# A change to a kernel

A Trainium2 kernel in raw Bass. Each change is traced through the code before it is run; then its result is given, and at the end why.

## The inputs

The reference program's inputs, by name, type and shape:

~~~text
x: float32 [6250, 96]
src: int32 [200000]
dst: int32 [200000]
edge_attr_17: float32 [200000, 17]
edge_attr_32: float32 [200000, 32]
L0_gnn_W: float32 [96, 96]
L0_gnn_b: float32 [96]
L1_gnn_mW1: float32 [128, 96]
L1_gnn_mb1: float32 [96]
L1_gnn_mW2: float32 [96, 96]
L1_gnn_mb2: float32 [96]
L1_gnn_gW1: float32 [128, 96]
L1_gnn_gb1: float32 [96]
L1_gnn_gW2: float32 [96, 1]
L1_gnn_gb2: float32 [1]
L1_gnn_uW1: float32 [192, 96]
L1_gnn_ub1: float32 [96]
L1_gnn_uW2: float32 [96, 96]
L1_gnn_ub2: float32 [96]
L1_gnn_ln_g: float32 [96]
L1_gnn_ln_b: float32 [96]
L2_gnn_W1: float32 [96, 17]
L2_gnn_b1: float32 [96]
L2_gnn_W2: float32 [96, 96]
L2_gnn_b2: float32 [96]
L2_gnn_Ws: float32 [96, 96]
L2_gnn_bs: float32 [96]
L2_gnn_Wn: float32 [96, 96]
L2_gnn_bn: float32 [96]
L3_gnn_W_in: float32 [96, 96]
L3_gnn_b_in: float32 [96]
L3_gnn_gcn_W: float32 [3, 96, 96]
L3_gnn_gcn_b: float32 [3, 96]
L3_gnn_W_out: float32 [96, 96]
L3_gnn_b_out: float32 [96]
~~~

## The kernel

This version passes the check below. Parts that the changes do not touch are left out, as marked.

~~~python
import numpy as np
import concourse.bass as bass
from concourse import mybir
# ... lines 4 to 9 stand in the diff
SP, PE, DVE, POOL, ACTE = (mybir.EngineType.SP, mybir.EngineType.PE, mybir.EngineType.DVE,
                           mybir.EngineType.Pool, mybir.EngineType.Activation)
P = 128
N, D, E = 6250, 96, 200000
EA, EB = 32, 17
NB = -(-N // P)
NP = NB * P
FULL = N // P
REST = N - FULL * P
SC = 16
COLS = -(-(-(-E // P)) // SC) * SC
LAST = E - (P - 1) * COLS
PADDED = COLS * P
ROWS = PADDED + P
assert 0 < LAST <= COLS and LAST % SC == 0
G = 4
GPI = 6
# ... lines 27 to 33 stand in the diff
class Signal:
    def __init__(self, ctx, nc, name):
        self.sem = ctx.enter_context(nc.semaphore(name))
        self.n = 0
def chain(eng, sig, ins):
    ins.then_inc(sig.sem, 1)
    sig.n += 1
    eng.wait_ge(sig.sem, sig.n)
def turns(eng, stages):
    def place(i, s, lag):
        q = i * GPI + (s - lag)
        if isinstance(i, int) and not 0 <= q < Q:
            return None
        return q, i if s >= lag else i - 1, (s - lag) % GPI
    def turn(i):
        for s in range(GPI):
            for work, *lags in stages:
                places = [place(i, s, lag) for lag in lags]
                if len(places) > 1 and any(places):
                    work(*places)
                elif places[0]:
                    work(*places[0])
    turn(0)
    with eng.Fori(1, Q // GPI) as i:
        turn(i)
    turn(Q // GPI)
    turn(Q // GPI + 1)
def wait_past(eng, sem, base, q):
    if isinstance(q, int) and q <= 0:
        return
    eng.wait_ge(sem, base + q)
def graph_kernel(nc, x_in, src_in, dst_in, e17, e32, w):
    out_h = w["out"]
    top = ExitStack()
    with top:
        def sem(name):
            return Signal(top, nc, name)
        def sbuf(name, shape, dt=F32, ctx=top):
            return ctx.enter_context(nc.sbuf_tensor(name, shape, dt))
        pairs_h = nc.dram_tensor("sorted_pairs", (ROWS, 2), I32, kind="Internal").ap()
        attr_a_h = nc.dram_tensor("sorted_attr_32", (ROWS, EA), F32, kind="Internal").ap()
        attr_b_h = nc.dram_tensor("sorted_attr_17", (ROWS, EB), F32, kind="Internal").ap()
        tab_h = nc.dram_tensor("node_rows", (NP, D), F32, kind="Internal").ap()
        tab2_h = nc.dram_tensor("node_rows_wide", (NP, 2 * D), F32, kind="Internal").ap()
# ... lines 78 to 90 left out
        iota = sbuf("iota", [P, P])
        ident = sbuf("ident", [P, P])
        s_sum = sbuf("s_sum", [P, NB])
        s_var = sbuf("s_var", [P, NB])
# ... lines 95 to 102 stand in the diff
        half_gb2 = sbuf("half_gb2", [P, 1])
        u1x = sbuf("u1x", [D, D])
        u1a = sbuf("u1a", [D, D])
# ... lines 106 to 109 left out
        w17 = sbuf("w17", [KB, D])
# ... lines 111 to 119 left out
        made = sem("made")
        vec = sem("vec")
# ... lines 122 to 125 left out
        columns = sem("columns")
# ... lines 127 to 130 left out
        copied = sem("copied")
# ... lines 132 to 148 left out
        idx_ready = [sem(f"idx_ready{k}") for k in range(GPI)]
        attr_ready = [sem(f"attr_ready{k}") for k in range(GPI)]
        gather_go = sem("gather_go")
        passed_t = sem("passed_t")
        passed_v = sem("passed_v")
        gathered = [sem(f"gathered{k}") for k in range(GPI)]
# ... lines 155 to 159 left out
        attrT = sem("attrT")
        attrT_kept = sem("attrT_kept")
        edge_mm = sem("edge_mm")
        edge_used = sem("edge_used")
        edge_act = sem("edge_act")
# ... lines 165 to 168 left out
        def dyn(start, n):
            return bass.ds(start, n)
        sort_ctx = ExitStack()
        with sort_ctx:
            def tmp(name, shape, dt=F32):
                return sbuf(name, shape, dt, sort_ctx)
            dst_i = tmp("dst_i", [P, COLS], I32)
            src_i = tmp("src_i", [P, COLS], I32)
            pairs = tmp("pairs", [P, COLS, 2], I32)
            next_i = tmp("next_i", [P, 1], I32)
            next_f = tmp("next_f", [P, 1])
# ... lines 180 to 185 stand in the diff
            pos = tmp("pos", [P, COLS])
            count = tmp("count", [P, NB])
            before = tmp("before", [P, P])
# ... lines 189 to 206 left out
            HC = SC // 2
            st_a = tmp("st_a", [P, 2, HC, EA])
            st_b = tmp("st_b", [P, 2, HC, EB])
# ... lines 210 to 217 stand in the diff
            ps_ctx = sort_ctx.enter_context(nc.psum_tensor("ps_sort", [P, 8, 512], F32))
            ps = ps_ctx
            with nc.Block("sort") as block:
                @block.sync
                def _(sp):
                    sp.wait_ge(vec.sem, 3)
                    for t, a in ((dst_i, dst_in), (src_i, src_in)):
                        lanes = a[0:(P - 1) * COLS].rearrange("(p j) -> p j", j=COLS)
                        last = a[(P - 1) * COLS:E].rearrange("(p j) -> p j", p=1)
                        sp.dma_start(t[0:96, :], lanes[0:96, :]).then_inc(loaded.sem, 16)
                        sp.dma_start(t[96:P - 1, :], lanes[96:P - 1, :]).then_inc(loaded.sem, 16)
                        sp.dma_start(t[P - 1:P, 0:LAST], last).then_inc(loaded.sem, 16)
                        if t is dst_i:
                            sp.dma_start(next_i[0:P - 2, :], lanes[1:P - 1, 0:1], allow_slow_non_contiguous=True).then_inc(loaded.sem, 16)
                            sp.dma_start(next_i[P - 2:P - 1, :], last[:, 0:1]).then_inc(loaded.sem, 16)
                    sp.wait_ge(rest.sem, 2)
                    sp.dma_start(pairs_h[PADDED:ROWS, :], no_pair[:, :]).then_inc(tails.sem, 16)
                    sp.dma_start(attr_a_h[PADDED:ROWS, :], zeros[:, 0:EA]).then_inc(tails.sem, 16)
                    sp.dma_start(attr_b_h[PADDED:ROWS, :], zeros[:, 0:EB]).then_inc(tails.sem, 16)
                    sp.wait_ge(tails.sem, 48)
                @block.scalar
                def _(a):
                    a.wait_ge(vec.sem, 5)
                    loads = [
# ... lines 242 to 251 stand in the diff
                        (u1x[:, :], w["L1_gnn_uW1"][0:D, :]), (u1a[:, :], w["L1_gnn_uW1"][D:2 * D, :]),
                        (ub1[:, :], w["L1_gnn_ub1"]),
                        (u2[0:D, :], w["L1_gnn_uW2"]), (u2[D:D + 1, :], w["L1_gnn_ub2"]),
                        (lng[:, :], w["L1_gnn_ln_g"].to_broadcast([P, D])),
                        (lnb[:, :], w["L1_gnn_ln_b"].to_broadcast([P, D])),
                        (w17[0:EB, :], w["L2_gnn_W1"]), (w17[EB:KB, :], w["L2_gnn_b1"]),
                        (w2w[0:D, :], w["L2_gnn_W2"]), (w2w[D:D + 1, :], w["L2_gnn_b2"]),
                        (wsT[0:D, :], w["L2_gnn_Ws"]), (wsT[D:D + 1, :], w["L2_gnn_bs"]),
                        (bn_row[D:D + 1, :], w["L2_gnn_bn"]), (wnT[:, :], w["L2_gnn_Wn"]),
                        (winT[0:D, :], w["L3_gnn_W_in"]), (winT[D:D + 1, :], w["L3_gnn_b_in"]),
                        (gcnT[:, :, :], w["L3_gnn_gcn_W"]),
# ... lines 263 to 268 stand in the diff
                    stored.n = 16 * len(loads)
                @block.gpsimd
                def _(g):
                    g.iota(iota[:, :], [[1, P]], base=0, channel_multiplier=0,
                           allow_small_or_imprecise_dtypes=True).then_inc(made.sem, 1)
                    g.iota(tile_no[:, :], [[1, T]], base=0, channel_multiplier=0,
                           allow_small_or_imprecise_dtypes=True).then_inc(made.sem, 1)
                    g.iota(row_f[:, :], [[P, T]], base=0, channel_multiplier=0,
                           allow_small_or_imprecise_dtypes=True).then_inc(made.sem, 1)
                    g.memset(ident[:, :], 0.0).then_inc(made.sem, 1)
                    g.memset(ones_p[:, :], 1.0).then_inc(made.sem, 1)
                    g.memset(before[:, :], 1.0).then_inc(made.sem, 1)
                    g.wait_ge(made.sem, 6)
                    g.affine_select(out=ident[:, :], in_=ident[:, :], compare_op=ALU.not_equal, fill=1.0,
                                    base=0, pattern=[[-1, P]], channel_multiplier=1).then_inc(made.sem, 1)
                    g.affine_select(out=before[:, :], in_=before[:, :], compare_op=ALU.is_gt, fill=0.0,
                                    base=0, pattern=[[1, P]], channel_multiplier=-1).then_inc(made.sem, 1)
                    g.memset(block_w[:, :], float(P)).then_inc(made.sem, 1)
                MADE = 9
                @block.vector
                def _(v):
                    chain(v, vec, v.memset(dst_i[:, :], NP - 1))
                    chain(v, vec, v.memset(src_i[:, :], 0))
                    chain(v, vec, v.memset(next_i[:, :], NP - 1))
                    chain(v, vec, v.memset(x[:, FULL:NB, :], 0.0))
                    chain(v, vec, v.memset(w0[:, D:D + 1], 0.0))
                    chain(v, rest, v.memset(zeros[:, :], 0.0))
                    chain(v, vec, v.memset(no_pair[:, 0:1], 0))
                    v.memset(no_pair[:, 1:2], 2 * NP).then_inc(rest.sem, 1)
                    chain(v, vec, v.memset(w0[D:D + 1, D:D + 1], 1.0))
                    chain(v, vec, v.memset(ones_c[:, :], 1.0))
                    chain(v, vec, v.memset(st_a[:, :, :, :], 0.0))
                    chain(v, vec, v.memset(st_b[:, :, :, :], 0.0))
# ... lines 302 to 307 stand in the diff
                    chain(v, vec, v.tensor_copy(pairs[:, :, 1], dst_i[:, :]))
                    chain(v, vec, v.tensor_tensor(mask[:, 0:COLS - 1], blk_f[:, 0:COLS - 1], blk_f[:, 1:COLS],
                                                  ALU.is_gt))
                    chain(v, vec, v.tensor_tensor(mask[:, COLS - 1:COLS], blk_f[:, COLS - 1:COLS], next_f[:, :],
                                                  ALU.is_gt))
                    chain(v, vec, v.reduce_sum(bad[:, :], mask[:, :], AX.X))
# ... lines 314 to 320 stand in the diff
                    v.wait_ge(vec.sem, vec.n)
                    chain(v, counted, v.tensor_copy(bad[:, :], bad[:, :]))
# ... lines 323 to 356 left out
                def _(pe):
                    pe.wait_ge(made.sem, MADE)
# ... lines 359 to 364 left out
                    for c in range(4):
                        last = pe.matmul(ps[:, 2 + c, 0:PC], block_w[:, :], tile_no[:, c * PC:(c + 1) * PC],
                                         start=True, stop=True)
                    last.then_inc(columns.sem, 1)
                    pe.wait_ge(columns.sem, 2)
                    for c in range(4):
# ... lines 371 to 383 stand in the diff
                        skip_runtime_bounds_check_because="a count of at most one")[1][0] == 1
                def both(eng, body):
# ... lines 386 to 391 left out
                def _(sp):
                    def load(i, k, last):
# ... lines 394 to 396 left out
                        for st, rows, flat in ((st_a, a_rows, e32), (st_b, b_rows, e17)):
                            sp.dma_start(st[0:96, k], rows[0:96, dyn(col, HC), :]).then_inc(stage_in[k].sem, 16)
                            sp.dma_start(st[96:P - 1, k],
                                         rows[96:P - 1, dyn(col, HC), :]).then_inc(stage_in[k].sem, 16)
                            if last:
                                sp.dma_start(st[P - 1:P, k].rearrange("p j c -> p (j c)"),
                                             flat[dyn(col + (P - 1) * COLS, HC), :]
                                             .rearrange("(o j) c -> o (j c)", o=1)).then_inc(stage_in[k].sem, 16)
                            else:
                                sp.sem_inc(stage_in[k].sem, 16)
# ... lines 407 to 415 left out
                    with sp.Else():
                        sp.dma_start(pairs_h[0:PADDED, :].rearrange("(p j) c -> p (j c)", j=COLS),
# ... lines 418 to 420 left out
                def _(a):
                    with a.If(is_unsorted(ACTE)):
                        a.sem_inc(copied.sem, 16 * COPIES)
                    with a.Else():
                        for to, of, c in ((attr_a_h, e32, EA), (attr_b_h, e17, EB)):
                            a.dma_start(to[0:E, :].rearrange("(p j) c -> p (j c)", p=1600),
# ... lines 427 to 433 stand in the diff
                        n0 = n_if = vec.n
                        with v.Fori(0, NB) as b:
                            v.tensor_scalar(mask[:, :], blk_f[:, :], iota[:, dyn(b, 1)], None,
                                            ALU.is_equal).then_inc(vec.sem, 1)
                            v.wait_ge(vec.sem, n0 + b * 3 + 1)
                            v.tensor_tensor_scan(rank[:, :], ones_c[:, :], mask[:, :], offs[:, dyn(b, 1)],
                                                 ALU.mult, ALU.add).then_inc(vec.sem, 1)
                            v.wait_ge(vec.sem, n0 + b * 3 + 2)
                            v.sem_inc(passed_v.sem, 1)
                            v.copy_predicated(pos[:, :], mask[:, :].bitcast(I32), rank[:, :]).then_inc(vec.sem, 1)
# ... lines 444 to 447 left out
                        chain(v, vec, v.tensor_copy(blk_i[:, :], pos[:, :]))
                        def body(i, k):
                            cols = dyn(i * SC + k * HC, HC)
# ... lines 451 to 453 left out
                            v.tensor_copy(pos_ring[:, k, :], blk_i[:, cols]).then_inc(placed.sem, 1)
                        both(v, body)
                    with v.Else():
                        v.sem_inc(vec.sem, vec.n - n_if)
                @block.gpsimd
                def _(g):
                    with g.If(is_unsorted(POOL)):
                        def body(i, k):
                            g.wait_ge(placed.sem, i * 2 + k + 1)
                            g.wait_ge(stage_in[k].sem, (i + 1) * 96)
                            g.sem_inc(scatter_go.sem, 1)
                            for j in range(HC):
                                for a, (to, of) in enumerate(((pairs_h, pair_ring), (attr_a_h, st_a),
                                                              (attr_b_h, st_b))):
                                    g.indirect_dma_start(
                                        out=to, out_offset=bass.IndirectOffsetOnAxis(ap=pos_ring[:, k, j:j + 1], axis=0),
                                        in_=of[:, k, j, :], in_offset=None).then_inc(scattered[k][a].sem, 16)
# ... lines 471 to 474 left out
                    with g.Else():
                        g.sem_inc(scatter_go.sem, 1)
        hT = sbuf("hT", [D + 1, NP])
# ... lines 478 to 482 left out
        with nc.Block("ones") as block:
            @block.gpsimd
            def _(g):
                g.memset(hT[D:D + 1, :], 1.0).then_inc(made.sem, 1)
                g.memset(uT[D:D + 1, :], 1.0).then_inc(made.sem, 1)
# ... lines 488 to 516 left out
        def norm_relu(table):
            with nc.Block() as block, nc.sbuf_tensor(nc_name("sq"), [P, NB, D], F32) as sq:
# ... lines 519 to 523 left out
                def _(g):
                    g.memset(accT[:, :], 0.0).then_inc(made.sem, 1)
# ... lines 526 to 536 left out
        def transpose_nodes(src, dstT):
            with nc.psum_tensor(nc_name("psT"), [P, 2, 4, P], F32) as ps, nc.Block() as block:
# ... lines 539 to 541 left out
                def _(pe):
                    for s in range(GS):
                        pe.wait_ge(turned_kept.sem, s + k0)
                        for j in range(GB):
                            last = pe.transpose(ps[0:D, j // 4, j % 4, :],
                                                src[:, s * GB + j, :],
                                                ident[:, :])
                        last.then_inc(turned.sem, 1)
                @block.scalar
                def _(a):
                    with a.Fori(0, GS) as s:
                        a.wait_ge(turned.sem, s + (t0 + 1))
                        a.activation(dstT[0:D, dyn(s * (GB * P), GB * P)], flat[0:D, 0:GB * P],
# ... lines 555 to 557 left out
        def node_product(terms, width, reader, use_scalar=False, extra=None):
            per = 1 if width > P else 4
            banks = -(-GB // (2 if width > P else 4))
            pitch = 512 // (2 if width > P else 4)
            with nc.psum_tensor(nc_name("psN"), [P, banks * 512 // pitch, pitch], F32) as ps, \
                    nc.Block() as block:
                p0, k0 = product.n, product_kept.n
                @block.tensor
                def _(pe):
                    for s in range(GS):
                        pe.wait_ge(product_kept.sem, s + k0)
                        for j in range(GB):
                            for n, (rowsT, k, wt) in enumerate(terms):
                                last = pe.matmul(ps[:, j, 0:width], rowsT[0:k, (s * GB + j) * P:(s * GB + j + 1) * P], wt,
                                                 start=(n == 0), stop=(n == len(terms) - 1))
                        last.then_inc(product.sem, 1)
                reader(block, ps, p0)
                if extra:
                    extra(block)
                product.n += GS
                product_kept.n += GS
        def edge_pass(kind, table, width, first=False):
            recs = kind != "copy"
            ctx = ExitStack()
            with ctx:
                def tmp(name, shape, dt=F32):
                    return sbuf(nc_name(name), shape, dt, ctx)
                def psum(name, shape):
                    return ctx.enter_context(nc.psum_tensor(nc_name(name), shape, F32))
                gw = width + 1 if first else width
                M = D + 1 if (first or kind == "gated") else D
                rows = tmp("rows", [P, GPI, G, gw])
# ... lines 590 to 602 stand in the diff
                    gate = tmp("gate", [P, 3, G])
                if kind == "filter":
                    ps_t = psum("ps_t", [P, 2, 512])
                    ps_e = psum("ps_e", [P, 2, 512])
                    ps_w = psum("ps_w", [P, 2, G, P])
                    aT = tmp("aT", [KB, 2, 512])
                    hid = tmp("hid", [D + 1, 2, 512])
                    msg = tmp("msg", [P, 3, G, D])
                base = {s: s.n for s in (idx_ready + attr_ready + gathered + [gather_go, fields, src_kept, hot, summed, added,
                                                                attrT, attrT_kept, edge_mm, edge_used, edge_act,
                                                                edge_mm2, logits, gate_ready, gate1])}
                rows_used = summed if kind == "copy" else edge_used
                block = ctx.enter_context(nc.Block())
                def past(eng, sig, q):
# ... lines 617 to 622 stand in the diff
                            skip_runtime_bounds_check_because="clamped to the last tile's row")[1]
                    def load(q, turn, r):
                        past(sp, rows_used, q - (GPI - 1))
                        if first:
                            past(sp, src_kept, q - (GPI - 1))
                            for j, row in enumerate(rows_of(q)):
                                sp.dma_start(idx_ring[:, r, j, :], pairs_h[dyn(row, P), :])\
                                    .then_inc(idx_ready[r].sem, 16)
                        else:
                            sp.dma_start(idx_ring[:, r, :, 0], src_all[:, dyn(q * G, G)])\
# ... lines 633 to 647 stand in the diff
                        g.wait_ge(made.sem, made.n + 1)
                        g.memset(hid[D:D + 1, :, :], 1.0).then_inc(made.sem, 1)
                    def gather(q, turn, r):
                        g.wait_ge(idx_ready[r].sem, base[idx_ready[r]] + (turn + 1) * (16 * (G if first else 1)))
                        g.sem_inc(gather_go.sem, 1)
                        for j in range(G):
                            idx = idx_ring[:, r, j, 0:1]
                            g.indirect_dma_start(
# ... lines 656 to 662 stand in the diff
                    if with_adds:
                        qa, _, ra = with_adds
                        cols = nc.values_load_multi_w_load_instructions(
                            tile_col[0:1, dyn(qa * G, G)], [DVE], min_val=0, max_val=(NB - 1) * P,
                            skip_runtime_bounds_check_because="columns of the blocks, at most the last block's")[1]
                        past(v, summed, qa + 1)
                    if with_hots:
                        q, turn, r = with_hots
                        if first:
                            v.wait_ge(idx_ready[r].sem, base[idx_ready[r]] + (turn + 1) * (16 * G))
                            cs = dyn(q * G, G)
                            v.tensor_tensor(lane_all[:, cs], idx_ring[:, r, :, 1], tile_node[:, cs],
                                            ALU.subtract).then_inc(fields.sem, 1)
                            past(v, fields, q + 1)
                        if kind == "gated":
                            past(v, gate_ready, q + 1)
                            v.tensor_scalar(gate[:, r % 3, :], th[:, r % 3, :], 1.0, None,
                                            ALU.add).then_inc(gate1.sem, 1)
                            past(v, gate1, q + 1)
                        past(v, summed, q - 1)
                    for j in range(G):
                        if with_hots:
                            lane = lane_all[:, dyn(q * G + j, 1)]
                            if kind == "gated":
                                last = v.tensor_scalar(hots[:, r % 2, j, :], iota[:, :], lane,
                                                       gate[:, r % 3, j:j + 1], ALU.is_equal, ALU.mult)
                            else:
                                last = v.tensor_scalar(hots[:, r % 2, j, :], iota[:, :], lane, None, ALU.is_equal)
                            if j == G - 1:
                                last.then_inc(hot.sem, 1)
                        if with_adds:
                            past(v, added, qa * G + j)
                            acc = accT[0:M, dyn(cols[j], P)]
                            v.tensor_tensor(acc, acc, ps_sum[0:M, ra % 2, j, :], ALU.add).then_inc(added.sem, 1)
                def sum_targets(pe, q, turn, r, what):
                    past(pe, hot, q + 1)
                    past(pe, added, (q - 1) * G)
                    for j in range(G):
                        last = pe.matmul(ps_sum[0:M, r % 2, j, :], what(r, j), hots[:, r % 2, j, :],
                                         start=True, stop=True)
                    last.then_inc(summed.sem, 1)
                def transposes(pe, q, turn, r, kk):
                    pe.wait_ge(attr_ready[r].sem, base[attr_ready[r]] + (turn + 1) * (16 * G))
                    past(pe, attrT_kept, q - 1)
                    pe.sem_inc(passed_t.sem, 1)
                    for j in range(G):
                        last = pe.transpose(ps_t[0:kk, r % 2, j * P:(j + 1) * P], attr_ring[:, r, j, :],
                                            ident[:, :])
                    last.then_inc(attrT.sem, 1)
                def keep_attrT(a, q, turn, r, kk, free):
                    past(a, attrT, q + 1)
                    past(a, free, q - 1)
                    a.activation(aT[:, r % 2, :], ps_t[0:kk, r % 2, :], ACT.Copy).then_inc(attrT_kept.sem, 1)
                if kind == "copy":
                    @block.tensor
                    def _(pe):
                        def work(q, turn, r):
                            rows_in(pe, turn, r)
                            sum_targets(pe, q, turn, r, lambda r, j: rows[:, r, j, 0:M])
                        if first:
                            pe.wait_ge(made.sem, made.n)
                        turns(pe, [(work, 0)])
                    @block.vector
                    def _(v):
                        turns(v, [(lambda new, old: hots_and_adds(v, new, old), 0, 1)])
                    if first:
                        @block.scalar
                        def _(a):
                            def keep(q, turn, r):
                                a.wait_ge(idx_ready[r].sem, base[idx_ready[r]] + (turn + 1) * (16 * G))
                                a.activation(src_all[:, dyn(q * G, G)], idx_ring[:, r, :, 0],
                                             ACT.Copy).then_inc(src_kept.sem, 1)
                            turns(a, [(keep, 0)])
                if kind == "gated":
                    @block.tensor
                    def _(pe):
                        pe.wait_ge(made.sem, made.n)
                        def edge_part(q, turn, r):
                            past(pe, attrT_kept, q + 1)
# ... lines 742 to 750 stand in the diff
                    def _(a):
                        def gelu(q, turn, r):
                            past(a, edge_used, q + 1)
                            v4 = act_ring[:, r % 3, :, :, 0:D].rearrange("p j a d -> p (j a) d")
                            a.activation(v4, v4, ACT.Gelu).then_inc(edge_act.sem, 1)
                        def tanh(q, turn, r):
                            past(a, logits, q + 1)
# ... lines 758 to 766 stand in the diff
                            past(v, summed, q - 2)
                            for c in range(2):
                                last = v.tensor_tensor(
                                    act_ring[:, r % 3, 2 * c:2 * c + 2, :, 0:D].rearrange("p j a d -> p (j a) d"),
                                    ps_e[:, r % 2, c, 0:4 * D].rearrange("p (j d) -> p j d", d=D),
                                    rows[:, r, 2 * c:2 * c + 2, :].rearrange("p j (a d) -> p (j a) d", d=D), ALU.add)
                            last.then_inc(edge_used.sem, 1)
                        def dots(q, turn, r):
                            past(v, edge_act, q + 1)
                            for j in range(G):
                                last = v.tensor_tensor_reduce(out=act_ring[:, r % 3, j, 1, 0:D], in0=act_ring[:, r % 3, j, 1, 0:D],
# ... lines 778 to 784 stand in the diff
                        pe.wait_ge(made.sem, made.n)
                        def layer1(q, turn, r):
                            past(pe, attrT_kept, q + 1)
                            past(pe, edge_act, q - 1)
                            pe.matmul(ps_e[0:D, r % 2, :], w17[:, :], aT[:, r % 2, :], start=True,
                                      stop=True).then_inc(edge_mm.sem, 1)
                        def layer2(q, turn, r):
                            past(pe, edge_act, q + 1)
                            past(pe, edge_used, q - 1)
                            for j in range(G):
                                last = pe.matmul(ps_w[:, r % 2, j, 0:D], hid[:, r % 2, j * P:(j + 1) * P], w2w[:, :],
                                                 start=True, stop=True)
                            last.then_inc(edge_mm2.sem, 1)
                        turns(pe, [(lambda q, t, r: transposes(pe, q, t, r, KB), 0), (layer1, 1), (layer2, 2),
                                   (lambda q, t, r: sum_targets(pe, q, t, r, lambda r, j: msg[:, r % 3, j, :]), 4)])
                    @block.scalar
                    def _(a):
                        def relu(q, turn, r):
                            past(a, edge_mm, q + 1)
                            past(a, edge_mm2, q - 1)
                            a.activation(hid[0:D, r % 2, :], ps_e[0:D, r % 2, :], ACT.Relu).then_inc(edge_act.sem, 1)
                        turns(a, [(lambda q, t, r: keep_attrT(a, q, t, r, KB, edge_mm), 0), (relu, 1)])
                    @block.vector
                    def _(v):
                        def times(q, turn, r):
                            rows_in(v, turn, r)
                            past(v, edge_mm2, q + 1)
                            past(v, summed, q - 2)
                            v.tensor_tensor(msg[:, r % 3, :, :], ps_w[:, r % 2, :, 0:D], rows[:, r, :, :],
                                            ALU.mult).then_inc(edge_used.sem, 1)
                        turns(v, [(lambda new, old: hots_and_adds(v, new, old), 4, 5), (times, 3)])
                for r in range(GPI):
                    uses = len(range(r, Q, GPI))
                    idx_ready[r].n += 16 * uses * (G if first else 1)
                    attr_ready[r].n += 16 * uses * G * recs
                    gathered[r].n += 16 * uses * G
                for s in (gather_go, hot, summed):
                    s.n += Q
                added.n += T
                if first:
# ... lines 825 to 833 stand in the diff
                        s.n += Q
        made.n = 11
        blocks_of = lambda t, s: t[:, dyn(s * GB, GB), :]
        part_bc = lambda t, s: t[:, dyn(s * GB, GB)].unsqueeze(2).to_broadcast([P, GB, D])
        def vector_reader(steps, n_chain):
            def reader(block, ps, p0):
                @block.vector
                def _(v):
                    v0 = vec.n
                    with v.Fori(0, GS) as s:
# ... lines 844 to 849 left out
                        last = steps(v, s, ps, link)
                        assert k[0] == n_chain
                        last.then_inc(product_kept.sem, 1)
# ... lines 853 to 862 left out
        made.n += 1
        edge_pass("copy", tab_h, D, first=True)
        def mean_update(v, s, ps, link):
            link(v.tensor_copy(part2[:, :], ps[:, 0:GB, D]))
            link(v.tensor_scalar(dinv[:, dyn(s * GB, GB)], part2[:, :], 1.0, None, ALU.add))
            link(v.tensor_scalar(part2[:, :], part2[:, :], 1.0, None, ALU.max))
            link(v.reciprocal(rdeg[:, dyn(s * GB, GB)], part2[:, :]))
            link(v.tensor_tensor(part[:, :, :], ps[:, 0:GB, 0:D], part_bc(rdeg, s), ALU.mult))
            return v.tensor_tensor(blocks_of(x, s), blocks_of(x, s), part[:, :, :], ALU.add)
        node_product([(accT, D + 1, w0[:, :])], D + 1, vector_reader(mean_update, 5))
# ... lines 873 to 883 left out
        made.n += 1
        transpose_nodes(h, hT)
        def keep_wide(block, ps, p0):
# ... lines 887 to 894 left out
            def _(sp):
                k0, s0 = product_kept.n, stored.n
                with sp.Fori(0, GS) as s:
                    sp.wait_ge(product_kept.sem, s + (k0 + 1))
# ... lines 899 to 905 stand in the diff
            cuts = ((0, 512), (512, GB * P))
            flat_a = ps_a[:, :, :].rearrange("p a b -> p (a b)")
# ... lines 908 to 911 left out
            def _(pe):
                with pe.Fori(0, GS) as s:
                    col = s * (GB * P)
                    pe.wait_ge(turned_kept.sem, s + tk0)
                    for n, (lo, hi) in enumerate(cuts):
                        last = pe.matmul(ps_a[0:D, n, 0:hi - lo], w2m[:, :], accT[:, dyn(col + lo, hi - lo)],
                                         start=True, stop=True)
                    last.then_inc(turned.sem, 1)
                    pe.wait_ge(turned_kept.sem, s + (tk0 + 1))
                    pe.wait_ge(hidden_kept.sem, s + hk0)
                    for n, (lo, hi) in enumerate(cuts):
                        pe.matmul(ps_b[0:D, n, 0:hi - lo], u1x[:, :], hT[0:D, dyn(col + lo, hi - lo)],
                                  start=True, stop=False)
                        last = pe.matmul(ps_b[0:D, n, 0:hi - lo], u1a[:, :], aggT[:, lo:hi], start=False, stop=True)
                    last.then_inc(hidden.sem, 1)
                    pe.wait_ge(hidden_kept.sem, s + (hk0 + 1))
                    pe.wait_ge(product_kept.sem, s + k0)
                    for j in range(GB):
                        last = pe.matmul(ps_c[:, j, 0:D], uT[:, j * P:(j + 1) * P], u2[:, :], start=True, stop=True)
                    last.then_inc(product.sem, 1)
            @block.scalar
            def _(a):
                a.sem_inc(hidden_kept.sem, 1)
# ... lines 935 to 950 left out
        with nc.Block() as block, nc.sbuf_tensor("sq_l1", [P, NB, D], F32) as sq:
# ... lines 952 to 958 left out
        made.n += 1
        transpose_nodes(h, hT)
        edge_pass("filter", tab_h, D)
# ... lines 962 to 964 left out
        node_product([(hT, D + 1, wsT[:, :]), (accT, D, wnT[:, :])], D, vector_reader(relu_add, 0))
        norm_relu(False)
        made.n += 1
        transpose_nodes(h, hT)
# ... lines 969 to 973 left out
        node_product([(hT, D + 1, winT[:, :])], D, vector_reader(enter, 1))
        for layer in range(3):
            store(tab_v, scaled[:, :, :])
            transpose_nodes(scaled, accT)
            edge_pass("copy", tab_h, D)
# ... lines 979 to 985 left out
            node_product([(accT, D, gcnT[:, layer, :])], D, vector_reader(convolve, 3))
        transpose_nodes(cur, hT)
        def finish_x(v, s, ps, link):
            return v.tensor_tensor(blocks_of(x, s), ps[:, 0:GB, 0:D], blocks_of(x, s), ALU.add)
        node_product([(hT, D + 1, woutT[:, :])], D, vector_reader(finish_x, 0))
# ... lines 991 to 1000 left out
def kernel(**inputs):
# ... lines 1002 to 1007 left out
    for name, value in inputs.items():
# ... lines 1009 to 1021 left out
        aps[name] = nc.dram_tensor(f"in_{name}", a.shape, _mybir.dt.from_np(a.dtype), kind="ExternalInput").ap()
# ... lines 1023 to 1026 left out
~~~

## The check

Each version is built for the chip and then run in the instruction-level simulator with its race detector on. The run must end, and the outputs must be finite and agree with the reference within bounds. A version can fail by a data race, a semaphore race, a deadlock, NaN or inf, wrong values, a read of memory that it has not written, or a refusal by the build. The simulator fills memory that was never written with NaN and refuses most reads of bytes that still belong to an earlier tile.

## Change 1, to the kernel above

~~~diff
--- before.py
+++ after.py
@@ -4,6 +4,7 @@
 from contextlib import ExitStack
 F32 = mybir.dt.float32
 I32 = mybir.dt.int32
+BF16 = mybir.dt.bfloat16
 ALU = mybir.AluOpType
 ACT = mybir.ActivationFunctionType
 AX = mybir.AxisListType
@@ -27,7 +28,9 @@
 TILES = (PADDED + NB * (P - 1)) // P
 Q = -(-TILES // G)
 T = Q * G
-KA, KB = EA + 1, EB + 1
+KB = EB + 1
+assert EA * G == P
+ZR = 8
 GB = 7
 GS = NB // GB
 EPS = 1e-5
@@ -95,8 +98,9 @@
         s_std = sbuf("s_std", [P, NB])
         s_rstd = sbuf("s_rstd", [P, NB])
         w0 = sbuf("w0", [D + 1, D + 1])
-        w1n = sbuf("w1n", [D, 2 * D])
-        w1e = sbuf("w1e", [KA, 2 * D])
+        w1n = sbuf("w1n", [D + 1, 2 * D])
+        w1e = sbuf("w1e", [P, 2 * D])
+        zeros = sbuf("zeros", [P, ZR * EA])
         w2m = sbuf("w2m", [D + 1, D])
         gw2 = sbuf("gw2", [P, D])
         gb2 = sbuf("gb2", [P, 1])
@@ -180,6 +184,8 @@
             bad = tmp("bad", [P, 1])
             blk_i = tmp("blk_i", [P, COLS], I32)
             blk_f = tmp("blk_f", [P, COLS])
+            blk_h = tmp("blk_h", [P, COLS], BF16)
+            mask_h = tmp("mask_h", [P, COLS], BF16)
             mask = tmp("mask", [P, COLS])
             ones_c = tmp("ones_c", [P, COLS])
             rank = tmp("rank", [P, COLS])
@@ -210,8 +216,6 @@
             pair_ring = tmp("pair_ring", [P, 2, HC, 2], I32)
             pos_ring = tmp("pos_ring", [P, 2, HC], I32)
             no_pair = tmp("no_pair", [P, 2], I32)
-            ZR = 8
-            zeros = tmp("zeros", [P, ZR * EA])
             assert (PADDED - E) % ZR == 0 and (PADDED - E) // ZR <= P
             PC = T // 4
             assert T % 4 == 0 and PC <= 512
@@ -242,10 +246,8 @@
                         (x[:, 0:FULL, :], x_in[0:FULL * P, :].rearrange("(b p) d -> p b d", p=P)),
                         (x[0:REST, FULL, :], x_in[FULL * P:N, :]),
                         (w0[0:D, 0:D], w["L0_gnn_W"]), (w0[D:D + 1, 0:D], w["L0_gnn_b"]),
-                        (w1n[:, 0:D], w["L1_gnn_mW1"][0:D, :]), (w1n[:, D:2 * D], w["L1_gnn_gW1"][0:D, :]),
-                        (w1e[0:EA, 0:D], w["L1_gnn_mW1"][D:D + EA, :]),
-                        (w1e[0:EA, D:2 * D], w["L1_gnn_gW1"][D:D + EA, :]),
-                        (w1e[EA:KA, 0:D], w["L1_gnn_mb1"]), (w1e[EA:KA, D:2 * D], w["L1_gnn_gb1"]),
+                        (w1n[0:D, 0:D], w["L1_gnn_mW1"][0:D, :]), (w1n[0:D, D:2 * D], w["L1_gnn_gW1"][0:D, :]),
+                        (w1n[D:D + 1, 0:D], w["L1_gnn_mb1"]), (w1n[D:D + 1, D:2 * D], w["L1_gnn_gb1"]),
                         (w2m[0:D, :], w["L1_gnn_mW2"]), (w2m[D:D + 1, :], w["L1_gnn_mb2"]),
                         (gw2[:, :], w["L1_gnn_gW2"].to_broadcast([P, D])),
                         (gb2[:, :], w["L1_gnn_gb2"].to_broadcast([P, 1])),
@@ -263,6 +265,9 @@
                         (gcnb[:, :, :], w["L3_gnn_gcn_b"].unsqueeze(0).to_broadcast([P, 3, D])),
                         (woutT[0:D, :], w["L3_gnn_W_out"]), (woutT[D:D + 1, :], w["L3_gnn_b_out"]),
                     ]
+                    for k in range(0, P, EA):
+                        loads.append((w1e[k:k + EA, 0:D], w["L1_gnn_mW1"][D:D + EA, :]))
+                        loads.append((w1e[k:k + EA, D:2 * D], w["L1_gnn_gW1"][D:D + EA, :]))
                     for dst, src in loads:
                         a.dma_start(dst, src).then_inc(stored.sem, 16)
                     a.wait_ge(stored.sem, 16 * len(loads))
@@ -302,6 +307,7 @@
                     v.wait_ge(loaded.sem, 128)
                     chain(v, vec, v.tensor_scalar(blk_i[:, :], dst_i[:, :], 7, None, ALU.logical_shift_right))
                     chain(v, vec, v.tensor_copy(blk_f[:, :], blk_i[:, :]))
+                    chain(v, vec, v.tensor_copy(blk_h[:, :], blk_i[:, :]))
                     chain(v, vec, v.tensor_scalar(next_i[:, :], next_i[:, :], 7, None, ALU.logical_shift_right))
                     chain(v, vec, v.tensor_copy(next_f[:, :], next_i[:, :]))
                     chain(v, vec, v.tensor_copy(pairs[:, :, 0], src_i[:, :]))
@@ -314,7 +320,7 @@
                     v.wait_ge(made.sem, MADE)
                     n0 = vec.n
                     with v.Fori(0, NB) as b:
-                        v.tensor_scalar(mask[:, :], blk_f[:, :], iota[:, dyn(b, 1)], None, ALU.is_equal,
+                        v.tensor_scalar(mask_h[:, :], blk_h[:, :], iota[:, dyn(b, 1)], None, ALU.is_equal,
                                         ALU.add, accum_out=count[:, dyn(b, 1)]).then_inc(vec.sem, 1)
                         v.wait_ge(vec.sem, n0 + b + 1)
                     vec.n = n0 + NB
@@ -371,13 +377,13 @@
                         last = pe.matmul(ps[0:1, 2 + c, 0:PC], gap_col[:, :], tile_no[:, c * PC:(c + 1) * PC],
                                          start=True, stop=True)
                     last.then_inc(columns.sem, 1)
+            COPIES = 4
             with nc.Block("arrange") as block:
                 a_rows = e32[0:(P - 1) * COLS, :].rearrange("(p j) c -> p j c", j=COLS)
                 b_rows = e17[0:(P - 1) * COLS, :].rearrange("(p j) c -> p j c", j=COLS)
                 LT = LAST // SC
                 ST = COLS // SC
                 ALL = ST * 16 * HC
-                COPIES = 4
                 def is_unsorted(eng):
                     return nc.values_load_multi_w_load_instructions(
                         disorder[0:1, 0:1], [eng], min_val=0, max_val=1,
@@ -427,7 +433,6 @@
                                         of.rearrange("(p j) c -> p (j c)", p=1600)).then_inc(copied.sem, 16)
                             a.dma_start(to[E:PADDED, :].rearrange("(p j) c -> p (j c)", j=ZR),
                                         zeros[0:(PADDED - E) // ZR, 0:ZR * c]).then_inc(copied.sem, 16)
-                        a.wait_ge(copied.sem, 16 * COPIES)
                 @block.vector
                 def _(v):
                     with v.If(is_unsorted(DVE)):
@@ -590,13 +595,11 @@
                 hots = tmp("hots", [P, 2, G, P])
                 ps_sum = psum("ps_sum", [P, 2, G, P])
                 if recs:
-                    KK, ones_at, attr_h = (KA, EA, attr_a_h) if kind == "gated" else (KB, EB, attr_b_h)
-                    attr_ring = tmp("attr_ring", [P, GPI, G, KK])
+                    attr_ring = tmp("attr_ring", [P, GPI, G, EA if kind == "gated" else KB])
                 idx_ring = tmp("idx_ring", [P, GPI, G, 2 if first else 1], I32)
                 if kind == "gated":
-                    ps_t = psum("ps_t", [P, 2, 512])
                     ps_e = psum("ps_e", [P, 2, 2, 512])
-                    aT = tmp("aT", [KA, 2, 512])
+                    aT = tmp("aT", [P, 2, P])
                     act_ring = tmp("act_ring", [P, 3, G, 2, D + 1])
                     z = tmp("z", [P, 3, G])
                     th = tmp("th", [P, 3, G])
@@ -617,6 +620,8 @@
                     wait_past(eng, sig.sem, base[sig], q)
                 @block.sync
                 def _(sp):
+                    if recs:
+                        sp.wait_ge(copied.sem, 16 * COPIES)
                     def rows_of(q):
                         return nc.values_load_multi_w_load_instructions(
                             tile_row[0:1, dyn(q * G, G)], [SP], min_val=0, max_val=PADDED,
@@ -633,15 +638,19 @@
                                 .then_inc(idx_ready[r].sem, 16)
                         if recs:
                             for j, row in enumerate(rows_of(q)):
-                                sp.dma_start(attr_ring[:, r, j, 0:ones_at], attr_h[dyn(row, P), :])\
-                                    .then_inc(attr_ready[r].sem, 16)
+                                if kind == "gated":
+                                    to = attr_ring[j * EA:(j + 1) * EA, r, :, :]
+                                    of = attr_a_h[dyn(row, P), :].rearrange("(c i) f -> i c f", i=EA)
+                                else:
+                                    to, of = attr_ring[:, r, j, 0:EB], attr_b_h[dyn(row, P), :]
+                                sp.dma_start(to, of).then_inc(attr_ready[r].sem, 16)
                     turns(sp, [(load, 0)])
                 @block.gpsimd
                 def _(g):
                     if first:
                         g.memset(rows[:, :, :, D:D + 1], 1.0).then_inc(made.sem, 1)
-                    if recs:
-                        g.memset(attr_ring[:, :, :, ones_at:KK], 1.0).then_inc(made.sem, 1)
+                    if kind == "filter":
+                        g.memset(attr_ring[:, :, :, EB:KB], 1.0).then_inc(made.sem, 1)
                     if kind == "gated":
                         g.memset(act_ring[:, :, :, 0, D:D + 1], 1.0).then_inc(made.sem, 1)
                     if kind == "filter":
@@ -656,7 +665,7 @@
                                 out=rows[:, r, j, 0:width], out_offset=None, in_=table,
                                 in_offset=bass.IndirectOffsetOnAxis(ap=idx, axis=0)).then_inc(gathered[r].sem, 16)
                     turns(g, [(gather, 0)])
-                made.n += first + 2 * recs
+                made.n += {"copy": int(first), "gated": 1, "filter": 2}[kind]
                 def rows_in(eng, turn, r):
                     eng.wait_ge(gathered[r].sem, base[gathered[r]] + (turn + 1) * (16 * G))
                 def hots_and_adds(v, with_hots, with_adds):
@@ -742,9 +751,10 @@
                             past(pe, edge_used, q - 1)
                             for j in range(G):
                                 last = pe.matmul(ps_e[:, r % 2, j // 2, (j % 2) * 2 * D:(j % 2 + 1) * 2 * D],
-                                                 aT[:, r % 2, j * P:(j + 1) * P], w1e[:, :], start=True, stop=True)
+                                                 aT[j * EA:(j + 1) * EA, r % 2, :], w1e[j * EA:(j + 1) * EA, :],
+                                                 start=True, stop=True, tile_position=(j * EA, 0))
                             last.then_inc(edge_mm.sem, 1)
-                        turns(pe, [(lambda q, t, r: transposes(pe, q, t, r, KA), 0), (edge_part, 1),
+                        turns(pe, [(edge_part, 1),
                                    (lambda q, t, r: sum_targets(pe, q, t, r,
                                                                 lambda r, j: act_ring[:, r % 3, j, 0, :]), 4)])
                     @block.scalar
@@ -758,9 +768,15 @@
                             past(a, gate1, q - 2)
                             a.activation(th[:, r % 3, :], z[:, r % 3, :], ACT.Tanh, bias=half_gb2[:, 0:1],
                                          scale=0.5).then_inc(gate_ready.sem, 1)
-                        turns(a, [(lambda q, t, r: keep_attrT(a, q, t, r, KA, edge_mm), 0), (gelu, 2), (tanh, 3)])
+                        turns(a, [(gelu, 2), (tanh, 3)])
                     @block.vector
                     def _(v):
+                        def turn_attrs(q, turn, r):
+                            v.wait_ge(attr_ready[r].sem, base[attr_ready[r]] + (turn + 1) * (16 * G))
+                            past(v, edge_mm, q - 1)
+                            v.sem_inc(passed_v.sem, 1)
+                            v.transpose(aT[:, r % 2, :], attr_ring[:, r, :, :].rearrange("p c f -> p (c f)"))\
+                                .then_inc(attrT_kept.sem, 1)
                         def combine(q, turn, r):
                             rows_in(v, turn, r)
                             past(v, edge_mm, q + 1)
@@ -778,7 +794,8 @@
                                                               in1=gw2[:, :], scale=1.0, scalar=0.0, op0=ALU.mult,
                                                               op1=ALU.add, accum_out=z[:, r % 3, j:j + 1])
                             last.then_inc(logits.sem, 1)
-                        turns(v, [(lambda new, old: hots_and_adds(v, new, old), 4, 5), (combine, 2), (dots, 3)])
+                        turns(v, [(lambda new, old: hots_and_adds(v, new, old), 4, 5), (combine, 2), (dots, 3),
+                                  (turn_attrs, 0)])
                 if kind == "filter":
                     @block.tensor
                     def _(pe):
@@ -825,9 +842,10 @@
                     fields.n += Q
                     src_kept.n += Q
                 if kind != "copy":
-                    for s in (attrT, attrT_kept, edge_mm, edge_used, edge_act):
+                    for s in (attrT_kept, edge_mm, edge_used, edge_act):
                         s.n += Q
                 if kind == "filter":
+                    attrT.n += Q
                     edge_mm2.n += Q
                 if kind == "gated":
                     for s in (logits, gate_ready, gate1):
@@ -899,7 +917,7 @@
                     sp.dma_start(tab2_v[:, dyn(s * GB, GB), :], wide[:, :, :]).then_inc(stored.sem, 16)
                 stored.n += 16 * GS
                 sp.wait_ge(stored.sem, stored.n)
-        node_product([(hT, D, w1n[:, :])], 2 * D, keep_wide)
+        node_product([(hT, D + 1, w1n[:, :])], 2 * D, keep_wide)
         edge_pass("gated", tab2_h, 2 * D)
         with nc.psum_tensor("ps_agg", [P, 2, 512], F32) as ps_a, nc.psum_tensor("ps_hid", [P, 2, 512], F32) as ps_b, \
                 nc.psum_tensor("ps_upd", [P, 8, P], F32) as ps_c, nc.Block() as block:
~~~

### Trace

1. Hunks in order.
- `BF16` alias. `KA` goes, `KB` stays, `assert EA * G == P`, `ZR = 8` at module level.
- `w1n` grows to 97 partitions, `w1e` to 128; `zeros` becomes long-lived.
- `blk_h`, `mask_h` in bf16, in the sort scope.
- Loads: the biases go into `w1n[D:D + 1]`; `w1e` gets four copies.
- The count loop reads `blk_h` and writes `mask_h`, accumulating into `count`.
- `COPIES` moves out; the `copied` wait leaves ACT and enters SP in passes with `recs`.
- `attr_ring` loses its ones column when gated; gated `ps_t` goes; `aT` becomes `[P, 2, P]`.
- The gated attribute DMA is blocked by 32; one memset fewer; `made.n` is recounted.
- `edge_part` uses row tiles of 32; PE transposes and ACT copies give way to DVE `turn_attrs`.
- `attrT.n` advances only for filter; `node_product` for L1 contracts over D + 1.

2. Sizes. COLS: 200000/128 rounds up to 1563, then to 1568. LAST = 864. PADDED = 200704; (200704 - 200000)/8 = 88 rows of `zeros`. NB = 49, TILES = 1616, Q = 404, T = 1616. The assertion holds: 32 * 4 = 128.

3. Count loop. Is bf16 exact? Block numbers run 0..48, padding being (NP - 1) >> 7 = 48, so bf16 holds them; the mask is 0 or 1. `accum_out=count[...]` stays F32, so a sum up to 1568 is not stored in low precision. The scalar `iota[:, dyn(b, 1)]` is a lone fp32 pointer scalar; the Trainium skill's Vector page lets it have its own dtype. `blk_h` is written from `blk_i` by a chained copy before `n0 = vec.n`, and `blk_i` is overwritten with `pos` only later. Inside the loop the wait is `n0 + b + 1`, one increment per trip, unchanged. The extra `chain` moves `vec.n` by one; SP's wait for 3 and ACT's for 5 refer to earlier memsets. `mask` is rewritten in the rank loop before its printed read there. Lines 323 to 356 are left out.

4. `zeros` and `copied`. With ACT's wait gone, the copies may still run after the sort scope closes. The SBUF source read by those copies is `zeros`, now allocated at top level; the other source is DRAM. It is memset on DVE before, and has no later printed writer. Four DMAs add 64, or `a.sem_inc(copied.sem, 16 * COPIES)` adds 64: one branch only. SP waits for 64 before its first attribute load in gated and filter; the copy passes do not load attributes. Only a full total satisfies the wait. Closed.

5. Weights. `w1e` rows k..k+31 for k = 0, 32, 64, 96 get both halves: all 128 × 192 elements. The appends precede both the loop and `stored.n = 16 * len(loads)`. `w1n` row 96 gets both biases. `hT[D:D + 1, :]` is set to 1.0 in "ones" and `transpose_nodes` writes only `0:D`, so `node_product` over 97 rows adds the bias once to each gathered row. The old ones row in the edge operand is gone, so the bias is not doubled.

6. Transposed layout. Tile j's DMA puts edge 32c + i, feature f, at partition 32j + i, column 32c + f. Shapes are `[32, 4, 32]` on both sides, and the SBUF partition comes from dim 0 alone. The DVE transpose turns each 32×32 block independently, as the skill's Vector page states. Block (j, c) becomes `aT[32j + f, 32c + i]`. Hence `aT[32j:32j+32]` is exactly tile j's attributes, features down, 128 edges across. It meets `w1e[32j:32j+32]`, so K = 32, M = 128, N = 192: right values.

7. Ones and `made`. Gated issues one memset (`act_ring` column D), filter two, copy `first`. The dictionary gives 1, 2 and that. In filter the wait at `made.n + 1` still follows the attribute memset. PE waits for `made.n` before using the ones. All gated `attr_ring` bytes are now DMA-written: four j groups × 32 partitions × 128 columns. No NaN remains.

8. `turn_attrs` counts. q = 0: waits `attr_ready[0]` for 64, `past(..., -1)` is skipped, writes aT slot 0. q = 2: waits edge_mm ≥ 1, so matmul 0 has finished reading slot 0. q = 200 (slot 2, turn 33): waits attr_ready for 34 * 64 and edge_mm ≥ 199, so q = 198 is done. q = 403: edge_mm ≥ 402. PE waits `attrT_kept` at q + 1. Ring reuse: load q waits edge_used ≥ q - 5, so combine(q - 6) has finished, after edge_mm and hence after turn_attrs of q - 6. Closed.

9. Can the new DVE placement deadlock? At step t DVE does hots(t-4)/adds(t-5), combine(t-2), dots(t-3), turn(t). combine(t-2) needs edge_part(t-2), whose inputs are turn(t-2) and combine(t-4), both from DVE step t-2. On PE it follows sum_targets(t-6), which needs hot(t-6) and adds(t-7) from step t-2. adds(t-5) need sum_targets(t-5), fed by hot(t-5) of step t-1. ACT's gelu(t-3) and tanh(t-4) need combine(t-3) and dots(t-4), both of step t-1. Every edge points backward, and the last turns drain without new loads. No cycle.

10. Signals. `attrT_kept` comes from DVE in gated and from ACT in filter, in separate blocks, and advances by Q in each. `attrT` advances by Q only where PE produces it. `passed_v` gains increments; the printed lines show no wait on it.

11. PSUM. Gated uses `ps_e` 4 banks and `ps_sum` 2, six in all. `ps_e[:, r % 2, j // 2, ...]` puts j = 0 (rows 0–31) and j = 1 (rows 32–63) in one bank and all quadrants, columns 0–191 and 192–383. The skill's PSUM page says different row tiles may not write one bank at the same time, with a collision measured on silicon. Nothing separates the two matmuls beyond PE order. Is that met in the check? TensorE matmuls start and complete in program order and the columns are disjoint, so an access-based detector sees one queue; a detector that models row tiles would report it. This is the one real weakness. Numerically it is sound: each matmul has `start=True, stop=True`, and clearing bits leaves the neighbour's data alone.

12. Operands and space. Positions 0, 32, 64, 96 match the start partitions of `aT` and `w1e`; fp32 in and PSUM out are legal. The sort scope gains 2 * 3136 = 6272 bytes before `hT` exists; later passes gain 1024 bytes of `zeros`, which gated returns through `aT` (4096 to 1024). The total cannot be formed.

13. Weighing. Layout, bias, counts and the late `copied` wait all close. The riskiest new access is the pair of row-tile writes into one `ps_e` bank: a hazard on the chip, and in the check only if row-tile concurrency is modelled. The transpose's reuse of `aT` is closed by `past(v, edge_mm, q - 1)`. A pass is expected, with a bank conflict as the chief alternative.

Verdict before the run: it passes the check (chance of passing: 69 in 100).

### Result

The version failed with a data race.

~~~text
PsumBankConflict: PSUM bank conflict (core 0): PE WRITE(ps_e_15) and the earlier PE WRITE(ps_e_15) both use PSUM bank 2, partitions 0-31, and nothing orders them: the earlier instruction is PE instruction #1775 and engine PE is only synchronized with PE instructions through #1774. PSUM collision: two Tensor Engine matmuls from different row tiles (stationary operands at SBUF partitions 0 and 32, tiling mode 32x128) write the same PSUM bank quadrant (partitions 0-127 and 0-127) without ordering. The PE array runs different row tiles of one tiling mode concurrently; on trn2 this is NRT error 1004 (PSUM_COLLISION) at 4 or more fp32 columns per matmul and silently wrong sums at 1-2 columns.
Prior Instruction I-3822 :  PE Matmult wait:S[attrT_kept]>=1 out=[dt.float32@ps_e_15_set:[[2048, 128], [1, 192]]] in=[dt.float32@w1e_set:[[192, 32], [1, 192]], dt.float32@aT_16_set:[[256, 32], [1, 128]]] start_tensor_calc=True stop_tensor_calc=True tile_size=(32, 128) tile_position=(0, 0) 
Current Instruction I-3823 :  PE Matmult out=[dt.float32@ps_e_15_set+192:[[2048, 128], [1, 192]]] in=[dt.float32@w1e_set+6144:[[192, 32], [1, 192]], dt.float32@aT_16_set+8192:[[256, 32], [1, 128]]] start_tensor_calc=True stop_tensor_calc=True tile_size=(32, 128) tile_position=(32, 0) 
~~~

## Trying a fix

Step 11 already found this: the write at `tile_position=(32, 0)` to `ps_e_15_set+192` and the earlier one at (0, 0) share bank 2 through `j // 2`, with queue order only. Tiles 2 and 3 repeat it. A repair can complete one tile per bank before the next; four banks per slot would exceed eight.

~~~diff
--- before.py
+++ after.py
@@ -165,4 +165,5 @@
         attrT_kept = sem("attrT_kept")
         edge_mm = sem("edge_mm")
+        tiles_in = sem("tiles_in")
         edge_used = sem("edge_used")
         edge_act = sem("edge_act")
@@ -614,5 +615,5 @@
                 base = {s: s.n for s in (idx_ready + attr_ready + gathered + [gather_go, fields, src_kept, hot, summed, added,
                                                                 attrT, attrT_kept, edge_mm, edge_used, edge_act,
-                                                                edge_mm2, logits, gate_ready, gate1])}
+                                                                edge_mm2, logits, gate_ready, gate1, tiles_in])}
                 rows_used = summed if kind == "copy" else edge_used
                 block = ctx.enter_context(nc.Block())
@@ -750,8 +751,12 @@
                             past(pe, attrT_kept, q + 1)
                             past(pe, edge_used, q - 1)
-                            for j in range(G):
+                            for j in (0, 2, 1, 3):
+                                if j == 1:
+                                    past(pe, tiles_in, q + 1)
                                 last = pe.matmul(ps_e[:, r % 2, j // 2, (j % 2) * 2 * D:(j % 2 + 1) * 2 * D],
                                                  aT[j * EA:(j + 1) * EA, r % 2, :], w1e[j * EA:(j + 1) * EA, :],
                                                  start=True, stop=True, tile_position=(j * EA, 0))
+                                if j == 2:
+                                    last.then_inc(tiles_in.sem, 1)
                             last.then_inc(edge_mm.sem, 1)
                         turns(pe, [(edge_part, 1),
@@ -849,5 +854,5 @@
                     edge_mm2.n += Q
                 if kind == "gated":
-                    for s in (logits, gate_ready, gate1):
+                    for s in (logits, gate_ready, gate1, tiles_in):
                         s.n += Q
         made.n = 11
~~~

Tiles 0 and 2 use the two banks, then `tiles_in` must reach q + 1 before tiles 1 and 3 reuse them. Group q + 2 is ordered by `edge_used`, behind `edge_mm`. The new count is one per group, and PE waits only for its own earlier matmul, so no cycle arises. PSUM stays at six banks. The remaining risk is a later fault in the blocked loads, DVE transpose or filter pass, which the first stop hid. Chance of passing: 80 in 100.

The patched version passed the check.

The run confirms that the wait on `tiles_in` between tiles 0 and 2 and tiles 1 and 3 removes the reported conflict and that no second fault follows in the check; the patched version was not run on a chip. The patch cures the fault: PE waits for a completed matmul in each bank before a different row tile writes there. It gives up the overlap of all four row tiles, leaving two at a time.

## Why change 1 failed

The deciding rule is in the message and on the PSUM page that step 11 cites: different row tiles of one tiling mode must not write one bank quadrant at the same time, and software must order them. Before the change, all four matmuls of `edge_part` read `aT` and `w1e` from partition 0. They used the same row tile, so PE queue order was enough.

A chip would be harmed too: the PSUM page reports error 1004 for such writes, measured at 4 or more columns, and here there are 192.

The trace in hindsight. Step 11 went wrong in its weighing. It found the exact pair and cited the rule, then discounted it: "TensorE matmuls start and complete in program order and the columns are disjoint, so an access-based detector sees one queue". Program order does not keep row tiles apart in time, and a collision goes by bank and quadrant, whatever the columns. `tile_position=(j * EA, 0)` beside `j // 2` in the output index showed the different row tiles and the shared bank before the run. "Numerically it is sound" was also too strong, since such writes can end in error 1004 or silently wrong sums. Step 13 called the pair a hazard on the chip, yet made its failure in the check conditional and still expected a pass.

Step 9 misread one wait by a group: `past(pe, added, (q - 1) * G)` makes sum_targets(t-6) need the adds only up to group t-8, from step t-3, not adds(t-7). The true need is the earlier one, so the finding of no cycle stands. The layout, bias and `attrT_kept` reasoning of steps 5, 6 and 8 agrees with the patched version, which keeps those lines and passes.

To carry over. When a change gives matmuls different row tiles of one tiling mode, check that no two of the row tiles write the same quadrant of one PSUM bank, or that a semaphore wait or an explicit drain separates those writes; disjoint columns and PE program order do not.
